# A change to a kernel

A Trainium2 kernel in raw Bass. Each change is traced through the code before it is run; then its result is given, and at the end why.

## The inputs

From the reference program:

~~~python
kernel_name = 'mk_adj_resnorm_d2_adj_r2_ad8b26'
_drawn_inputs = setup_inputs
def setup_inputs(seed: int=0):
    np.random.seed(seed)
    _w = jnp.asarray
    def _rec_inputs():
        import jax
        import jax.numpy as jnp
        _gk = jax.random.key(seed)
        x = -9.806e-05 + 1 * jax.random.normal(jax.random.fold_in(_gk, 1), (4096, 64), jnp.float32)
        _a = jax.random.bernoulli(jax.random.fold_in(_gk, 2), 0.000976562, (4096, 4096))
        _a = jnp.logical_or(_a, jnp.swapaxes(_a, -1, -2))
        _a = jnp.logical_or(_a, jnp.eye(4096, dtype=bool))
        adj = _a.astype(jnp.int32)
        return (x, adj)
    x, adj = _rec_inputs()
    def _L0_gnn_setup():
        import jax, jax.numpy as jnp
        import numpy as np
        ALPHA = 0.2
        NEG_BIG = -9000000000000000.0
        key = jax.random.key(seed)
        k1, k2, k3, k4, k5 = jax.random.split(key, 5)
        N, M, F_in, F_out = (4096, 4096, 64, 64)
        item_embs = jax.random.normal(k1, (N, F_in), dtype=jnp.float32)
        entity_embs = jax.random.normal(k2, (M, F_in), dtype=jnp.float32)
        adj = jax.random.randint(k3, (N, M), 0, 2, dtype=jnp.int32)
        W = jax.random.normal(k4, (F_in, F_out), dtype=jnp.float32)
        a = jax.random.normal(k5, (2 * F_out, 1), dtype=jnp.float32)
        return {'item_embs': item_embs, 'entity_embs': entity_embs, 'adj': adj, 'W': W, 'a': a}
    _L0_gnn_all = _L0_gnn_setup()
    _L0_gnn_in = {k: v for k, v in _L0_gnn_all.items() if k in ('entity_embs', 'W', 'a')}
    del _L0_gnn_all
    def _L1_gnn_setup():
        import jax, jax.numpy as jnp
        import numpy as np
        N = 6144
        IN_C = 64
        OUT_C = 64
        NEG_INF = -1000000000.0
        key = jax.random.key(seed)
        k1, k2, k3, k4 = jax.random.split(key, 4)
        x = jax.random.normal(k1, (N, IN_C), dtype=jnp.float32)
        edge_index = jax.random.randint(k2, (N, N), 0, 2, dtype=jnp.int32)
        weight_w = jax.random.normal(k3, (IN_C, OUT_C), dtype=jnp.float32) * (1.0 / np.sqrt(IN_C))
        weight_a = jax.random.normal(k4, (2 * OUT_C, 1), dtype=jnp.float32) * (1.0 / np.sqrt(OUT_C))
        bias = jnp.zeros((OUT_C,), dtype=jnp.float32)
        return {'x': x, 'edge_index': edge_index, 'weight_w': weight_w, 'weight_a': weight_a, 'bias': bias}
    _L1_gnn_all = _L1_gnn_setup()
    _L1_gnn_in = {k: v for k, v in _L1_gnn_all.items() if k in ('weight_w', 'weight_a', 'bias')}
    del _L1_gnn_all
    return {'x': x, 'adj': adj, 'L0_gnn_entity_embs': _L0_gnn_in['entity_embs'], 'L0_gnn_W': _L0_gnn_in['W'], 'L0_gnn_a': _L0_gnn_in['a'], 'L1_gnn_weight_w': _L1_gnn_in['weight_w'], 'L1_gnn_weight_a': _L1_gnn_in['weight_a'], 'L1_gnn_bias': _L1_gnn_in['bias']}
def setup_inputs(seed=0):
    import zlib
    import numpy as np
    out = dict(_drawn_inputs(seed))
    spreads = {'L1_gnn_bias': (0.0, 0.1)}
    factors = {}
    for name, (base, spread) in spreads.items():
        noise = np.random.default_rng([zlib.crc32(name.encode()), seed]).standard_normal(out[name].shape)
        drawn = base * np.exp(spread * noise) if base else spread * noise
        out[name] = jnp.asarray(drawn.astype(out[name].dtype))
    for name, factor in factors.items():
        out[name] = (out[name] * factor).astype(out[name].dtype)
    return out
~~~

## The kernel

This version passes the check below.

~~~python
from contextlib import ExitStack
import concourse.bass as bass
from concourse import mybir
F32 = mybir.dt.float32
BF16 = mybir.dt.bfloat16
FP8 = mybir.dt.float8e4
I8 = mybir.dt.int8
I32 = mybir.dt.int32
ALU = mybir.AluOpType
ACT = mybir.ActivationFunctionType
AX = mybir.AxisListType
P = 128
ALPHAS = (0.2, 0.01)
LN_EPS = 1e-5
ONE_AS_INT8, HALF_AS_INT8 = 56.0, 48.0
MASK_MARGIN = 60.0
WIDTHS = ((4, 8, 8, 8, 4), (2, 6, 8, 8, 6, 2))
SEEDS = ((16,22,22,10,0), (26, 22, 18, 10, 0, 0))
def build(nc, x, adj, E, W0, a0, W1, a1, bias, out):
    N, F = x.shape
    F1 = F + 1
    G = 32
    JT = N // P
    chunks = [(l, sum(w[:c]), w[c]) for l, w in enumerate(WIDTHS) for c in range(len(w))]
    NCH = len(chunks)
    NC = len(WIDTHS[0])
    assert all(sum(w) == JT for w in WIDTHS)
    RT = max(max(w) for w in WIDTHS)
    CW = RT * P
    HALF = N // 2
    Q = 4
    QW = N // Q
    BY_ACT = WIDTHS[0][0] + WIDTHS[0][1]
    AHEAD = 2 * (WIDTHS[0][0] + 2)
    EARLY_J = 10
    EARLY = 4
    LEAD = 1
    LAG = 2
    SETUP_AT = 5
    GT = 4
    PB = 3
    ZB = 3
    BANK = 512
    FIRSTS = (0, NC)
    LASTS = (NC - 1, NCH - 1)
    u_scr = nc.dram_tensor("u_row_scratch", [N], BF16, kind="Internal").ap()
    s_scr = nc.dram_tensor("S_rows_scratch", [2, N], F32, kind="Internal").ap()
    with ExitStack() as ctx:
        def sb(name, shape, dt=F32):
            return ctx.enter_context(nc.sbuf_tensor(name, shape, dt))
        def sem(name):
            return ctx.enter_context(nc.semaphore(name))
        v = sb("v", [P, JT, N], FP8)
        v_bytes = v[:, :, :].bitcast(I8)
        adj_in = sb("adj_in", [P, 2, HALF], I32)
        u_row = sb("u_row", [P, N], BF16)
        S_row = sb("S_row", [P, 2, CW])
        Pm = sb("Pm", [P, PB, CW])
        VE = sb("VE", [P, JT, F])
        X = sb("X", [P, JT, F])
        junk = sb("junk", [P, 2, 5 * N // 16], I8)
        D = sb("D", [P, 2, RT, P], BF16)
        identf = sb("identf", [P, P])
        identb = sb("identb", [P, P], BF16)
        o = sb("o", [P, RT, F1])
        tAB = sb("tAB", [P, RT * (F1 + F)])
        tA = tAB[:, 0:RT * F1].rearrange("p (r f) -> p r f", f=F1)
        tB = tAB[:, RT * F1:].rearrange("p (r f) -> p r f", f=F)
        acc_sums = tAB[:, 0:CW // 2]
        acc_dens = tAB[:, CW // 2:CW // 2 + 2 * P]
        wbc = sb("wbc", [P, 4, F])
        bias_bc = sb("bias_bc", [P, F])
        W1d = sb("W1d", [P, P])
        pick = sb("pick", [P, 4])
        ones = sb("ones", [P, G])
        onesb = sb("onesb", [P, P], BF16)
        totW = sb("totW", [P, F1])
        t_col = sb("t_col", [P, JT])
        s_col = sb("s_col", [P, JT])
        S_col = sb("S_col", [P, JT])
        tau_col = sb("tau_col", [P, JT])
        ntau_col = sb("ntau_col", [P, JT])
        ebias = sb("ebias", [P, 2, JT])
        uS = sb("uS", [P, 2, JT])
        rowsU = sb("rowsU", [JT, P], BF16)
        rowsS = sb("rowsS", [JT, P])
        um = sb("um", [P, RT, Q])
        um8, T8, a8, A8, g8 = (sb(n, [P, RT]) for n in ("um8", "T8", "a8", "A8", "g8"))
        flag = sb("flag", [P, 2, RT])
        rden, tot1, mean, tot2, var, rstd, mhalf = (
            sb(n, [P, RT]) for n in ("rden", "tot1", "mean", "tot2", "var", "rstd", "mhalf"))
        u_unit = sb("u_unit", [P, JT])
        g_unit = sb("g_unit", [P, JT])
        ext = sb("ext", [P, 3])
        g3 = sb("g3", [P, 3])
        uoff = sb("uoff", [P, 2])
        tmin, halfR, Alo1, Alo2, Alo, K = (sb(n, [P, 1]) for n in ("tmin", "halfR", "Alo1", "Alo2", "Alo", "K"))
        tanh_bias = sb("tanh_bias", [P, 1])
        acol = sb("acol", [F, 4])
        prod = Pm[:, 0:2, :].rearrange("p a b -> p (a b)").rearrange("p (n f) -> p n f", f=F)
        xprod = S_row[:, :, :].rearrange("p a b -> p (a b)").rearrange("p (n f) -> p n f", f=F)
        arep = tB[0:F, :, :].rearrange("p a b -> p (a b)").rearrange("p (k m) -> p k m", m=P)
        wraw = o[0:F, 0:2, 0:F]
        wT = tA[0:F, 0:2, 0:F]
        wabs = tA[:, 2, 0:F]
        colsum = tA[:, 7, 0:F]
        totrep = tAB[0:F, 0:P]
        zps = ctx.enter_context(nc.psum_tensor("zps", [P, ZB, CW], F32))
        acc = ctx.enter_context(nc.psum_tensor("acc", [P, 2, BANK], F32))
        w_loaded, b_loaded, e_loaded, x_loaded = sem("w_loaded"), sem("b_loaded"), sem("e_loaded"), sem("x_loaded")
        adj_landed = [sem("adj_landed0"), sem("adj_landed1")]
        S_landed = [sem("S_landed0"), sem("S_landed1")]
        u_landed = [sem(f"u_landed{c}") for c in range(NC)]
        scr_written, out_written = sem("scr_written"), sem("out_written")
        memsets, ident_done, identb_done = sem("memsets"), sem("ident_done"), sem("identb_done")
        arep_done, wT_turned, wT_saved = sem("arep_done"), sem("wT_turned"), sem("wT_saved")
        wbc_done, wbc_saved, pick_done = sem("wbc_done"), sem("wbc_saved"), sem("pick_done")
        W1d_loaded = sem("W1d_loaded")
        S_first_written = sem("S_first_written")
        S_first_landed = [sem("S_first_landed0"), sem("S_first_landed1")]
        xprod_done, udiag_done, uspread_done, u_saved = (
            sem(n) for n in ("xprod_done", "udiag_done", "uspread_done", "u_saved"))
        ext_done, g3_done, ebias_done = sem("ext_done"), sem("g3_done"), sem("ebias_done")
        uS_ready, uS_turned, rows_saved = sem("uS_ready"), sem("uS_turned"), sem("rows_saved")
        colsum_done, tot_done, totrep_saved = sem("colsum_done"), sem("tot_done"), sem("totrep_saved")
        totW_done, totW_saved = sem("totW_done"), sem("totW_saved")
        tanh_done, compared, max_done, D_ready = sem("tanh_done"), sem("compared"), sem("max_done"), sem("D_ready")
        turned, z_done, exp_done, pv_done = sem("turned"), sem("z_done"), sem("exp_done"), sem("pv_done")
        seed_done = sem("seed_done")
        acc_saved, proj_done, o_saved = sem("acc_saved"), sem("proj_done"), sem("o_saved")
        flag_added, rden_done, min_done, elu_done = sem("flag_added"), sem("rden_done"), sem("min_done"), sem("elu_done")
        y_done, tot1_done, sq_done, tot2_done = sem("y_done"), sem("tot1_done"), sem("sq_done"), sem("tot2_done")
        rstd_done, new_done = sem("rstd_done"), sem("new_done")
        sprod_done, tprod_done = sem("sprod_done"), sem("tprod_done")
        dve_chain, pool_chain = sem("dve_chain"), sem("pool_chain")
        block = ctx.enter_context(nc.Block())
        def layer(C):
            return chunks[C][0]
        def R(C):
            return chunks[C][2]
        def xcols(C):
            return slice(chunks[C][1], chunks[C][1] + chunks[C][2])
        def rows(C):
            return slice(chunks[C][1] * P, (chunks[C][1] + chunks[C][2]) * P)
        def written(event):
            return 32 * min(event, NC - 1) + 16 * (event == NC)
        def early(q):
            n = chunks[NC - 1][1]
            if q == Q - 1:
                return slice(n * P, N)
            return slice(q * n // (Q - 1) * P, (q + 1) * n // (Q - 1) * P)
        def u_of(q):
            return [c for c in range(NC) if early(q).start < rows(c).stop and rows(c).start < early(q).stop]
        users = []
        for C in range(NCH):
            for J in range(JT):
                if C in FIRSTS:
                    users += [("totals", layer(C))] * (J == 2) + [("totals W", layer(C))] * (J == 5)
                else:
                    users += [("sums", C - 1)] * (J == 4) + [("rows", C - 1)] * (J == 22 and layer(C) == 0)
                users += [("step", JT * C + J)]
            if C in LASTS:
                users += [("sums", C)]
                if layer(C) == 0:
                    users += [("u", C), ("rows", C)]
        place = {user: n for n, user in enumerate(users)}
        def buf(what, number):
            return place[what, number] % ZB
        def wait_buf(eng, what, number):
            n = place[what, number]
            if n >= ZB:
                what, number = users[n - ZB]
                eng.wait_ge({"step": exp_done, "sums": o_saved, "rows": rows_saved, "totals": totrep_saved,
                             "totals W": totW_saved, "u": u_saved}[what],
                            {"rows": number + 2, "u": JT // GT + 1}.get(what, number + 1))
        seeded_steps = set()
        for C in range(NCH):
            may = []
            for k in range(JT * C, JT * (C + 1)):
                what, number = users[place["step", k] - ZB] if place["step", k] >= ZB else (None, None)
                if what == "step" and R(number // JT) >= R(C):
                    may.append(k)
            n = SEEDS[layer(C)][C - FIRSTS[layer(C)]]
            seeded_steps |= {k for i, k in enumerate(may) if (i + 1) * n // len(may) > i * n // len(may)}
        def seeded(k):
            return k in seeded_steps
        def seeds(k):
            return sum(seeded(i) for i in range(k))
        def wait_v(eng, H):
            if H < 2 * BY_ACT:
                eng.wait_ge(tanh_done, H + 1)
            else:
                eng.wait_ge(compared, H + 1 - 2 * BY_ACT)
        def wait_S(eng, C):
            if C < 2:
                eng.wait_ge(S_first_landed[C], 16)
            else:
                eng.wait_ge(S_landed[C % 2], 16 * (C // 2))
        def group_tiles(C):
            return 2 if R(C) > 4 else 1
        def pieces_before(C):
            return Q * sum(R(c) for c in range(C))
        def u_bank(g):
            z = g // 2 % 2 if g < JT // GT else buf("u", NC - 1)
            return zps[:, z, g % 2 * BANK:(g % 2 + 1) * BANK]
        def udiag(g):
            return D[:, g // 2 % 2, g % 2 * GT:(g % 2 + 1) * GT, :]
        def stored(C):
            return 16 * (C - NC + 1)
        def z_work(k):
            return 0.0 if seeded(k) else 0.1 + 0.118 * R(k // JT)
        pieces_at = {}
        for C in range(NCH):
            if C == NC:
                first, end, n = JT * C - JT + EARLY_J, JT * C, (Q - 2) * R(C)
                pieces = [(C, i, i % R(C), i // R(C)) for i in range(n)]
            elif C not in FIRSTS:
                first, end, n = JT * (C - 1) - EARLY * (C - 1 not in FIRSTS), JT * C - EARLY, Q * R(C)
                pieces = [(C, i, i // Q, i % Q) for i in range(n)]
            else:
                continue
            weight = 1.5 if BY_ACT <= chunks[C][1] and layer(C) == 0 else 1.0
            share = (sum(z_work(k) for k in range(first, end)) + weight * n) / (end - first)
            done = 0.0
            for k in range(first, end):
                done += z_work(k)
                while pieces and (done + weight / 2 < share * (k + 1 - first) or k == end - 1):
                    pieces_at.setdefault(k, []).append(pieces.pop(0))
                    done += weight
        convert_at = {}
        for k in range(JT * (NC - 1)):
            for C, _, r, q in pieces_at.get(k, []):
                H = 2 * (chunks[C][1] + r) + q // 2
                if q % 2 == 0 and H >= AHEAD:
                    convert_at.setdefault(max(0, k - LEAD), []).append(H)
        def chain(eng, sem_, count):
            def link(ins):
                count[0] += 1
                ins.then_inc(sem_, 1)
                eng.wait_ge(sem_, count[0])
            return link
        @block.sync
        def _(sp):
            def load_half(H):
                if H >= 2:
                    wait_v(sp, H - 2)
                sp.dma_start(adj_in[:, H % 2, :], adj[H // 2 * P:(H // 2 + 1) * P, H % 2 * HALF:(H % 2 + 1) * HALF])\
                    .then_inc(adj_landed[H % 2], 16)
            def load_S(C):
                if C >= 2:
                    sp.wait_ge(z_done, JT * (C - 1) - seeds(JT * (C - 1)))
                    sp.wait_ge(seed_done, seeds(JT * (C - 1)))
                sp.dma_start(S_row[:, C % 2, 0:R(C) * P], s_scr[layer(C):layer(C) + 1, rows(C)]
                             .broadcast_to([P, R(C) * P])).then_inc(S_landed[C % 2], 16)
            def store_rows(C):
                sp.wait_ge(rows_saved, C + 2)
                if C < NC - 1:
                    sp.dma_start(u_scr[rows(C)].rearrange("(n m) -> n m", m=P), rowsU[0:R(C), :])\
                        .then_inc(scr_written, 16)
                sp.dma_start(s_scr[1, rows(C)].rearrange("(n m) -> n m", m=P), rowsS[0:R(C), :])\
                    .then_inc(scr_written, 16)
            def load_u(C):
                sp.dma_start(u_row[:, rows(C)], u_scr[rows(C)].rearrange("(one n) -> one n", one=1)
                             .broadcast_to([P, R(C) * P])).then_inc(u_landed[C], 16)
            def store_out(C):
                sp.wait_ge(new_done, C + 1)
                sp.dma_start(out[rows(C), :].rearrange("(r p) f -> p r f", p=P), tB[:, 0:R(C), :])\
                    .then_inc(out_written, 16)
            sp.dma_start(wraw[:, 0, :], W0).then_inc(w_loaded, 16)
            for k in range(2):
                sp.dma_start(acol[:, k:k + 1], a0[k * F:(k + 1) * F, :]).then_inc(w_loaded, 16)
            sp.dma_start(VE[:, :, :], E.rearrange("(n p) f -> p n f", p=P)).then_inc(e_loaded, 16)
            for H in range(AHEAD):
                load_half(H)
            for C in range(NCH):
                for J in range(JT):
                    for H in convert_at.get(JT * C + J, []):
                        load_half(H)
                if C == NC - 1:
                    sp.wait_ge(max_done, pieces_before(NC))
                    sp.wait_ge(scr_written, written(NC - 2))
                    for c in range(NC - 2):
                        load_u(c)
                    load_S(NC)
                    store_rows(NC - 2)
                    sp.wait_ge(scr_written, written(NC - 1))
                    load_u(NC - 2)
                    store_rows(NC - 1)
                    sp.wait_ge(scr_written, written(NC))
                    load_S(NC + 1)
                elif 1 <= C < NC:
                    store_rows(C - 1)
                    load_S(C + 1)
                elif NC < C < NCH - 1:
                    load_S(C + 1)
                if C > NC:
                    store_out(C - 1)
            store_out(NCH - 1)
            sp.wait_ge(out_written, stored(NCH - 1))
        def epilogue(eng, ns, link, C, sums=None, squares=None, inverse=None, scores=None):
            n = R(C)
            b3 = [P, n, F]
            xs = X[:, xcols(C), :]
            h, tAf, tBf = o[:, 0:n, 0:F], tA[:, 0:n, 0:F], tB[:, 0:n, :]
            def per_row(t):
                return t.unsqueeze(2).broadcast_to(b3)
            def per_feature(t):
                return t.unsqueeze(1).broadcast_to(b3)
            eng.wait_ge(totW_saved, layer(C) + 1)
            eng.wait_ge(proj_done, C + 1)
            eng.wait_ge(D_ready, C + 1)
            link(ns.tensor_tensor(tA[:, 0:n, :], flag[:, C % 2, 0:n].unsqueeze(2).broadcast_to([P, n, F1]),
                                  totW[:, :].unsqueeze(1).broadcast_to([P, n, F1]), ALU.mult))
            eng.wait_ge(o_saved, C + 1)
            ns.tensor_tensor(o[:, 0:n, :], o[:, 0:n, :], tA[:, 0:n, :], ALU.add).then_inc(flag_added, 1)
            if C in LASTS:
                reciprocal(C)
            eng.wait_ge(rden_done, C + 1)
            link(ns.tensor_tensor(h, h, per_row(rden[:, 0:n]), ALU.mult))
            if C == 0:
                eng.wait_ge(x_loaded, 16)
            link(ns.tensor_tensor(tBf, h, xs, ALU.add))
            if layer(C) == 0:
                ns.tensor_scalar(tAf, tBf, 0.0, -3.0e38, ALU.min, ALU.max).then_inc(min_done, 1)
                eng.wait_ge(min_done, C + 1)
                link(ns.tensor_tensor(tBf, tBf, tAf, ALU.subtract))
                link(ns.tensor_tensor(tBf, tBf, xs, ALU.add))
                eng.wait_ge(elu_done, C + 1)
                link(ns.tensor_scalar(h, h, 1.0, -1.0, ALU.mult, ALU.add))
                ns.tensor_tensor(tBf, tBf, h, ALU.add).then_inc(y_done, 1)
            else:
                if C == NC:
                    eng.wait_ge(b_loaded, 16)
                ns.tensor_tensor(tBf, tBf, per_feature(bias_bc[:, :]), ALU.add).then_inc(y_done, 1)
            if C in LASTS:
                sums(C)
            eng.wait_ge(tot1_done, C + 1)
            link(ns.tensor_scalar(mean[:, 0:n], tot1[:, 0:n], -1.0 / F, 0.0, ALU.mult, ALU.add))
            link(ns.tensor_tensor(tBf, tBf, per_row(mean[:, 0:n]), ALU.add))
            ns.tensor_tensor(tAf, tBf, tBf, ALU.mult).then_inc(sq_done, 1)
            (squares if C in LASTS else inverse)(C)
            eng.wait_ge(rstd_done, C + 1)
            ns.tensor_tensor(xs if layer(C) == 0 else tBf, tBf, per_row(rstd[:, 0:n]), ALU.mult).then_inc(new_done, 1)
            if layer(C) == 0:
                eng.wait_ge(new_done, C + 1)
                ns.tensor_tensor(tAf, xs, per_feature(wbc[:, 2, :]), ALU.mult).then_inc(sprod_done, 1)
                ns.tensor_tensor(tBf, xs, per_feature(wbc[:, 3, :]), ALU.mult).then_inc(tprod_done, 1)
                if C in LASTS:
                    scores(C)
        def reciprocal(C):
            nc.vector.wait_ge(flag_added, C + 1)
            nc.vector.reciprocal(rden[:, 0:R(C)], o[:, 0:R(C), F]).then_inc(rden_done, 1)
        @block.gpsimd
        def _(pool):
            link = chain(pool, pool_chain, [0])
            g = nc.gpsimd
            g.memset(identf[:, :], 0.0).then_inc(ident_done, 1)
            g.memset(W1d[:, :], 0.0).then_inc(memsets, 1)
            g.memset(totW[:, F:F1], float(N)).then_inc(memsets, 1)
            g.memset(ones[:, :], 1.0).then_inc(memsets, 1)
            g.memset(onesb[:, :], 1.0).then_inc(memsets, 1)
            for tiles, byte, value in ((slice(0, BY_ACT), ONE_AS_INT8, 1.0), (slice(BY_ACT, JT), HALF_AS_INT8, 0.5)):
                g.memset(u_unit[:, tiles], 1.0 / byte).then_inc(memsets, 1)
                g.memset(g_unit[:, tiles], 1.0 / value).then_inc(memsets, 1)
            g.memset(mhalf[:, :], -0.5).then_inc(memsets, 1)
            pool.wait_ge(ident_done, 1)
            g.affine_select(out=identf[:, :], in_=identf[:, :], compare_op=ALU.not_equal, fill=1.0,
                            base=0, pattern=[[-1, P]], channel_multiplier=1).then_inc(ident_done, 1)
            def inverse(C):
                pool.wait_ge(tot2_done, C + 1)
                link(g.tensor_scalar(var[:, 0:R(C)], tot2[:, 0:R(C)], 1.0 / F, LN_EPS, ALU.mult, ALU.add))
                g.tensor_tensor(rstd[:, 0:R(C)], var[:, 0:R(C)], mhalf[:, 0:R(C)], ALU.pow).then_inc(rstd_done, 1)
            def extremes(l):
                pool.wait_ge(ext_done, l + 1)
                g.partition_all_reduce(g3[:, :], ext[:, :], P, bass.bass_isa.ReduceOp.max).then_inc(g3_done, 1)
            pool.wait_ge(wbc_saved, 1)
            pool.wait_ge(x_loaded, 16)
            g.tensor_tensor(xprod, X[:, :, :], wbc[:, 0, :].unsqueeze(1).broadcast_to([P, JT, F]), ALU.mult)\
                .then_inc(xprod_done, 1)
            extremes(0)
            pool.wait_ge(rows_saved, 1)
            pool.dma_start(s_scr[0, :].rearrange("(n m) -> n m", m=P), rowsS[:, :]).then_inc(S_first_written, 16)
            pool.wait_ge(S_first_written, 16)
            for C in range(2):
                pool.dma_start(S_row[:, C, 0:R(C) * P], s_scr[0:1, rows(C)].broadcast_to([P, R(C) * P]))\
                    .then_inc(S_first_landed[C], 16)
            pool.wait_ge(memsets, 5)
            for C in range(NCH):
                if C in LASTS:
                    inverse(C)
                else:
                    epilogue(pool, g, link, C, inverse=inverse)
                if C == NC - 1:
                    extremes(1)
        @block.scalar
        def _(act):
            a = nc.scalar
            act.dma_start(wraw[:, 1, :], W1).then_inc(w_loaded, 16)
            for k in range(2):
                act.dma_start(acol[:, 2 + k:3 + k], a1[k * F:(k + 1) * F, :]).then_inc(w_loaded, 16)
            act.dma_start(X[:, :, :], x.rearrange("(n p) f -> p n f", p=P)).then_inc(x_loaded, 16)
            act.wait_ge(memsets, 1)
            for half in range(2):
                act.dma_start(W1d[half * F:(half + 1) * F, half * F:(half + 1) * F], W1).then_inc(W1d_loaded, 16)
            act.dma_start(bias_bc[:, :], bias.rearrange("(one f) -> one f", one=1).broadcast_to([P, F]))\
                .then_inc(b_loaded, 16)
            def convert(H):
                act.wait_ge(adj_landed[H % 2], 16 * (H // 2 + 1))
                a.activation(v[:, H // 2, H % 2 * HALF:(H % 2 + 1) * HALF], adj_in[:, H % 2, :], ACT.Tanh,
                             bias=tanh_bias[:, :], scale=40.0, saturate=False).then_inc(tanh_done, 1)
            def save_rows(C):
                act.wait_ge(uS_turned, C + 2)
                if C:
                    act.wait_ge(scr_written, written(C))
                else:
                    act.wait_ge(S_first_written, 16)
                if C < NC - 1:
                    a.activation(rowsU[0:R(C), :], zps[0:R(C), buf("rows", C), 0:P], ACT.Copy)
                a.activation(rowsS[0:R(C), :], zps[0:R(C), buf("rows", C), BANK:BANK + P], ACT.Copy)\
                    .then_inc(rows_saved, 1)
            def save_u(g, sl):
                act.wait_ge(uspread_done, g + 1)
                a.activation(u_row[:, sl], u_bank(g)[:, 0:sl.stop - sl.start], ACT.Copy).then_inc(u_saved, 1)
            def save_totals(l):
                act.wait_ge(tot_done, l + 1)
                a.activation(totrep, zps[0:F, buf("totals", l), 0:1].broadcast_to([F, P]), ACT.Copy)\
                    .then_inc(totrep_saved, 1)
            def save_totals_W(l):
                act.wait_ge(totW_done, l + 1)
                if l:
                    act.wait_ge(flag_added, NC)
                a.activation(totW[:, 0:F], zps[:, buf("totals W", l), 0:F], ACT.Copy)\
                    .then_inc(totW_saved, 1)
            def save_acc(C):
                act.wait_ge(pv_done, JT * (C + 1))
                if 1 <= C <= NC:
                    act.wait_ge(uS_ready, C + 1)
                if C > NC:
                    act.wait_ge(out_written, stored(C - 1))
                w, n = R(C) // 2 * P, group_tiles(C)
                a.activation(acc_sums[:, 0:w], acc[:, 0, 0:w], ACT.Copy)
                groups = R(C) // n * G
                a.activation(acc_dens[0:groups, 0:n * P], acc[0:groups, 1, 0:n * P], ACT.Copy)\
                    .then_inc(acc_saved, 1)
            def save_o(C):
                act.wait_ge(proj_done, C + 1)
                if C:
                    act.wait_ge(new_done, C)
                h, n = R(C) // 2, group_tiles(C)
                groups = R(C) // n
                z = zps[:, buf("sums", C), :]
                for s in range(2):
                    a.activation(o[:, s * h:(s + 1) * h, 0:F], z[:, 0:h * P]
                                 .rearrange("p (r s f) -> p s r f", s=2, f=F)[:, s], ACT.Copy)
                a.activation(o[:, 0:R(C), F].rearrange("p (q r) -> p r q", r=n),
                             z[:, BANK:BANK + 4 * n].rearrange("p (r q) -> p r q", q=4)[:, :, 0:groups],
                             ACT.Copy).then_inc(o_saved, 1)
            def elu_exp(C):
                act.wait_ge(min_done, C + 1)
                a.activation(o[:, 0:R(C), 0:F], tA[:, 0:R(C), 0:F], ACT.Exp).then_inc(elu_done, 1)
            act.wait_ge(identb_done, 1)
            for H in range(SETUP_AT):
                convert(H)
            for g in range(JT // GT):
                save_u(g, slice(g * GT * P, (g + 1) * GT * P))
            for H in range(SETUP_AT, AHEAD):
                convert(H)
            for C in range(NCH):
                act.wait_ge(ebias_done, 3 * (layer(C) + 1))
                wait_S(act, C)
                for J in range(JT):
                    k = JT * C + J
                    if C not in FIRSTS:
                        if J == 2:
                            save_acc(C - 1)
                        if J == 5:
                            save_o(C - 1)
                        if J == 10 and layer(C) == 0:
                            elu_exp(C - 1)
                        if J == 23 and layer(C) == 0:
                            save_rows(C - 1)
                    elif J == 3:
                        save_totals(layer(C))
                    elif J == 6:
                        save_totals_W(layer(C))
                    for H in convert_at.get(JT * C + J, []):
                        if H < 2 * BY_ACT:
                            convert(H)
                    if J + 1 < JT and seeded(k + 1):
                        wait_buf(act, "step", k + 1)
                        a.activation(zps[:, buf("step", k + 1), 0:R(C) * P], S_row[:, C % 2, 0:R(C) * P], ACT.Relu,
                                     bias=ntau_col[:, J + 1:J + 2]).then_inc(seed_done, 1)
                    if seeded(k):
                        act.wait_ge(turned, k + 1)
                    else:
                        act.wait_ge(z_done, k + 1 - seeds(k))
                    if k >= PB:
                        act.wait_ge(pv_done, k - PB + 1)
                    a.activation(Pm[:, k % PB, 0:R(C) * P], zps[:, buf("step", k), 0:R(C) * P], ACT.Exp,
                                 bias=ebias[:, int(seeded(k)), J:J + 1])\
                        .then_inc(exp_done, 1)
                if C in LASTS:
                    save_acc(C)
                    save_o(C)
                    if layer(C) == 0:
                        elu_exp(C)
                        act.wait_ge(max_done, pieces_before(NC))
                        save_u(JT // GT, rows(C))
                        save_rows(C)
        @block.vector
        def _(dve):
            link = chain(dve, dve_chain, [0])
            d = nc.vector
            d.memset(tanh_bias[:, :], -20.0).then_inc(identb_done, 1)
            dve.wait_ge(w_loaded, 96)
            for k in range(4):
                ins = d.tensor_copy(arep[:, k, :], acol[:, k:k + 1].broadcast_to([F, P]))
                ins.then_inc(arep_done, 1)
            dve.wait_ge(ident_done, 2)
            d.tensor_copy(identb[:, :], identf[:, :]).then_inc(identb_done, 1)
            for q in range(4):
                last = d.tensor_copy(pick[:, q:q + 1], identf[:, q * G:q * G + 1])
            last.then_inc(pick_done, 1)
            dve.wait_ge(wT_turned, 1)
            d.tensor_copy(wT, zps[0:F, 0:2, 0:F]).then_inc(wT_saved, 1)
            dve.wait_ge(wbc_done, 1)
            d.tensor_copy(wbc[:, :, :], zps[:, 1, BANK:BANK + 4 * F].rearrange("p (k f) -> p k f", f=F))\
                .then_inc(wbc_saved, 1)
            dve.wait_ge(wbc_saved, 1)
            dve.wait_ge(e_loaded, 16)
            link(d.tensor_tensor(prod, VE[:, :, :], wbc[:, 1, :].unsqueeze(1).broadcast_to([P, JT, F]), ALU.mult))
            link(d.tensor_reduce(t_col[:, :], prod, AX.X, ALU.add))
            dve.wait_ge(xprod_done, 1)
            link(d.tensor_reduce(s_col[:, :], xprod, AX.X, ALU.add))
            def scalars(l):
                al = ALPHAS[l]
                link(d.tensor_reduce(ext[:, 0:1], t_col[:, :], AX.X, ALU.max))
                link(d.tensor_reduce(ext[:, 1:2], t_col[:, :], AX.X, ALU.min))
                link(d.tensor_reduce(ext[:, 2:3], s_col[:, :], AX.X, ALU.min))
                d.tensor_scalar(ext[:, 1:3], ext[:, 1:3], -1.0, None, ALU.mult).then_inc(ext_done, 1)
                if l == 0:
                    d.tensor_scalar(uS[:, 1, :], s_col[:, :], -(1.0 - al), None, ALU.mult).then_inc(uS_ready, 1)
                link(d.tensor_scalar(S_col[:, :], s_col[:, :], -(1.0 - al), None, ALU.mult))
                link(d.tensor_scalar(tau_col[:, :], t_col[:, :], 1.0 - al, None, ALU.mult))
                dve.wait_ge(g3_done, l + 1)
                link(d.tensor_scalar(tmin[:, :], g3[:, 1:2], -1.0, None, ALU.mult))
                if l == 0:
                    link(d.tensor_scalar(uoff[:, 0:1], g3[:, 1:2], 1.0, None, ALU.add))
                link(d.tensor_tensor(halfR[:, :], g3[:, 0:1], g3[:, 1:2], ALU.add))
                link(d.tensor_scalar(halfR[:, :], halfR[:, :], 0.5, MASK_MARGIN, ALU.mult, ALU.add))
                link(d.tensor_scalar(Alo1[:, :], g3[:, 2:3], -(1.0 - al), None, ALU.mult))
                link(d.scalar_tensor_tensor(Alo2[:, :], g3[:, 0:1], -al, Alo1[:, :], ALU.mult, ALU.add))
                link(d.scalar_tensor_tensor(Alo[:, :], g3[:, 0:1], -1.0, Alo2[:, :], ALU.mult, ALU.min))
                link(d.tensor_tensor(K[:, :], Alo[:, :], halfR[:, :], ALU.subtract))
                if l:
                    dve.wait_ge(exp_done, JT * NC)
                d.tensor_scalar(ntau_col[:, :], t_col[:, :], al - 1.0, None, ALU.mult).then_inc(ebias_done, 1)
                d.tensor_scalar(ebias[:, 0, :], t_col[:, :], al, K[:, 0:1], ALU.mult, ALU.add).then_inc(ebias_done, 1)
                d.tensor_scalar(ebias[:, 1, :], t_col[:, :], K[:, 0:1], None, ALU.add).then_inc(ebias_done, 1)
            def column_totals(l):
                V = (VE, X)[l]
                d.tensor_reduce(colsum, V[:, :, :].rearrange("p n f -> p f n"), AX.X, ALU.add).then_inc(colsum_done, 1)
            def compare(H):
                dve.wait_ge(adj_landed[H % 2], 16 * (H // 2 + 1))
                d.tensor_scalar(v[:, H // 2, H % 2 * HALF:(H % 2 + 1) * HALF], adj_in[:, H % 2, :], 0.0, 0.5,
                                ALU.is_gt, ALU.subtract, saturate=False).then_inc(compared, 1)
            def row_max(C, n, r, q):
                at = pieces_before(C) + n
                rt = chunks[C][1] + r
                cols = slice(q * QW, (q + 1) * QW)
                if layer(C) == 0:
                    wait_v(dve, 2 * rt + q // 2)
                if C == 0:
                    dve.wait_ge(u_saved, (q + 1) * QW // (GT * P))
                if C == NC:
                    cols = early(q)
                    for c in u_of(q):
                        if c < NC - 1:
                            dve.wait_ge(u_landed[c], 16)
                        else:
                            dve.wait_ge(u_saved, JT // GT + 1)
                if at >= 2:
                    dve.wait_ge(max_done, at - 1)
                d.tensor_tensor_reduce(out=junk[:, at % 2, 0:cols.stop - cols.start],
                                       in0=v_bytes[:, rt, cols], in1=u_row[:, cols], scale=1.0, scalar=-3.0e38,
                                       op0=ALU.mult, op1=ALU.max, accum_out=um[:, r, q:q + 1]).then_inc(max_done, 1)
            def diagonals(C):
                l, xc = layer(C), xcols(C)
                al = ALPHAS[l]
                n = R(C)
                um8_, T_, a_, A_, g_ = (b[:, 0:n] for b in (um8, T8, a8, A8, g8))
                dve.wait_ge(max_done, pieces_before(C + 1))
                link(d.tensor_reduce(um8_, um[:, 0:n, :], AX.X, ALU.max))
                link(d.tensor_tensor(T_, um8_, u_unit[:, xc], ALU.mult))
                link(d.tensor_scalar(T_, T_, uoff[:, l:l + 1], tmin[:, 0:1], ALU.subtract, ALU.max))
                link(d.scalar_tensor_tensor(a_, T_, -al, S_col[:, xc], ALU.mult, ALU.subtract))
                link(d.scalar_tensor_tensor(A_, T_, -1.0, a_, ALU.mult, ALU.min))
                link(d.scalar_tensor_tensor(g_, A_, K[:, 0:1], g_unit[:, xc], ALU.subtract, ALU.mult))
                if C >= 2:
                    dve.wait_ge(flag_added, C - 1)
                    dve.wait_ge(turned, JT * (C - 1))
                link(d.tensor_scalar(flag[:, C % 2, 0:n], um8_, 0.0, 1.0, ALU.is_lt, ALU.mult))
                for r in range(n):
                    last = d.tensor_scalar(D[:, C % 2, r, :], identb[:, :], g8[:, r:r + 1], None, ALU.mult)
                last.then_inc(D_ready, 1)
            def spread_u(g, u, n):
                if g >= GT:
                    dve.wait_ge(uspread_done, g - GT + 1)
                d.tensor_tensor(udiag(g)[:, 0:n, :], identb[:, :].unsqueeze(1).broadcast_to([P, n, P]),
                                u.unsqueeze(2).broadcast_to([P, n, P]), ALU.mult).then_inc(udiag_done, 1)
            def sums(C):
                dve.wait_ge(y_done, C + 1)
                d.tensor_reduce(tot1[:, 0:R(C)], tB[:, 0:R(C), :], AX.X, ALU.add).then_inc(tot1_done, 1)
            def squares(C):
                dve.wait_ge(sq_done, C + 1)
                d.tensor_reduce(tot2[:, 0:R(C)], tA[:, 0:R(C), 0:F], AX.X, ALU.add).then_inc(tot2_done, 1)
            def scores(C):
                xc = xcols(C)
                dve.wait_ge(sprod_done, C + 1)
                link(d.tensor_reduce(s_col[:, xc], tA[:, 0:R(C), 0:F], AX.X, ALU.add))
                dve.wait_ge(tprod_done, C + 1)
                link(d.tensor_reduce(t_col[:, xc], tB[:, 0:R(C), :], AX.X, ALU.add))
                dve.wait_ge(uS_turned, C + 1)
                d.tensor_scalar(uS[:, 0, 0:R(C)], t_col[:, xc], uoff[:, 1:2], None, ALU.add)
                d.tensor_scalar(uS[:, 1, 0:R(C)], s_col[:, xc], -(1.0 - ALPHAS[1]), None, ALU.mult)\
                    .then_inc(uS_ready, 1)
            scalars(0)
            link(d.tensor_scalar(uS[:, 0, :], t_col[:, :], uoff[:, 0:1], None, ALU.add))
            for g in range(JT // GT):
                spread_u(g, uS[:, 0, g * GT:(g + 1) * GT], GT)
            dve.wait_ge(uS_turned, 1)
            d.tensor_copy(rowsS[:, :], acc[0:JT, 1, 0:P]).then_inc(rows_saved, 1)
            link(d.scalar_tensor_tensor(wabs, wbc[:, 3, :], -1.0, wbc[:, 3, :], ALU.mult, ALU.max))
            link(d.tensor_reduce(uoff[:, 1:2], wabs, AX.X, ALU.add))
            link(d.tensor_scalar(uoff[:, 1:2], uoff[:, 1:2], float(F) ** 0.5, 1.0, ALU.mult, ALU.add))
            dve.wait_ge(memsets, 9)
            for n in range(Q * R(0)):
                row_max(0, n, n // Q, n % Q)
            diagonals(0)
            for C in range(NCH):
                wait_S(dve, C)
                nxt = C + 1
                for J in range(JT):
                    k = JT * C + J
                    if C not in FIRSTS:
                        if J == 7:
                            reciprocal(C - 1)
                        if J == 13:
                            sums(C - 1)
                        if J == 17:
                            squares(C - 1)
                        if J == 21 and layer(C) == 0:
                            scores(C - 1)
                    if not seeded(k):
                        dve.wait_ge(turned, k + 1)
                        z = zps[:, buf("step", k), 0:R(C) * P]
                        d.scalar_tensor_tensor(z, S_row[:, C % 2, 0:R(C) * P], tau_col[:, J:J + 1], z,
                                               ALU.max, ALU.add).then_inc(z_done, 1)
                    if J == 1 and C in FIRSTS:
                        column_totals(layer(C))
                    for H in convert_at.get(JT * C + J, []):
                        if H >= 2 * BY_ACT:
                            compare(H)
                    if J == JT - EARLY and nxt < NCH and nxt != NC:
                        diagonals(nxt)
                    for piece in pieces_at.get(k, []):
                        row_max(*piece)
                if C == NC - 1:
                    for n in range((Q - 2) * R(NC), (Q - 1) * R(NC)):
                        row_max(NC, n, n % R(NC), n // R(NC))
                    epilogue(dve, d, link, C, sums, squares, None, scores)
                    dve.wait_ge(uS_ready, NC + 1)
                    spread_u(JT // GT, uS[:, 0, 0:R(C)], R(C))
                    scalars(1)
                    for n in range((Q - 1) * R(NC), Q * R(NC)):
                        row_max(NC, n, n % R(NC), n // R(NC))
                    diagonals(NC)
                if C == NCH - 1:
                    epilogue(dve, d, link, C, sums, squares)
        @block.tensor
        def _(pe):
            t = nc.tensor
            pe.wait_ge(w_loaded, 96)
            pe.wait_ge(ident_done, 2)
            for l in range(2):
                last = t.transpose(zps[0:F, l, 0:F], wraw[:, l, :], identf[0:F, 0:F])
            last.then_inc(wT_turned, 1)
            pe.wait_ge(arep_done, 4)
            pe.wait_ge(wT_saved, 1)
            for k in range(4):
                last = t.matmul(zps[:, 1, BANK + k * F:BANK + (k + 1) * F], arep[:, k, :], wT[:, k // 2, :],
                                start=True, stop=True)
            last.then_inc(wbc_done, 1)
            def turn_rows(C):
                pe.wait_ge(uS_ready, C + 2)
                wait_buf(pe, "rows", C)
                z, n = buf("rows", C), R(C)
                if C < NC - 1:
                    t.transpose(zps[0:n, z, 0:P], uS[:, 0, 0:n], identf[:, :])
                t.transpose(zps[0:n, z, BANK:BANK + P], uS[:, 1, 0:n], identf[:, :]).then_inc(uS_turned, 1)
            def spread_u(g, n):
                pe.wait_ge(udiag_done, g + 1)
                if g == JT // GT:
                    wait_buf(pe, "u", NC - 1)
                elif g >= GT:
                    pe.wait_ge(u_saved, g - GT + 1)
                t.matmul(u_bank(g)[:, 0:n * P], onesb[:, :], udiag(g)[:, 0:n, :].rearrange("p n m -> p (n m)"),
                         start=True, stop=True).then_inc(uspread_done, 1)
            def totals(l):
                pe.wait_ge(colsum_done, l + 1)
                wait_buf(pe, "totals", l)
                t.matmul(zps[0:F, buf("totals", l), 0:1], colsum, ones[:, 0:1], start=True, stop=True)\
                    .then_inc(tot_done, 1)
            def totals_W(l):
                pe.wait_ge(totrep_saved, l + 1)
                wait_buf(pe, "totals W", l)
                t.matmul(zps[:, buf("totals W", l), 0:F], totrep, (identf, W1d)[l][0:F, 0:F],
                         start=True, stop=True).then_inc(totW_done, 1)
            def project(C):
                pe.wait_ge(acc_saved, C + 1)
                wait_buf(pe, "sums", C)
                z = buf("sums", C)
                for r in range(R(C) // 2):
                    t.matmul(zps[:, z, r * P:(r + 1) * P], acc_sums[:, r * P:(r + 1) * P],
                             (identf, W1d)[layer(C)][:, :], start=True, stop=True)
                n, groups = group_tiles(C), R(C) // group_tiles(C)
                for r in range(n):
                    last = t.matmul(zps[:, z, BANK + r * 4:BANK + r * 4 + groups],
                                    acc_dens[0:groups * G, r * P:(r + 1) * P], pick[0:groups * G, 0:groups],
                                    start=True, stop=True)
                last.then_inc(proj_done, 1)
            def product(k):
                C, J = k // JT, k % JT
                if J == 0:
                    if C == 0:
                        pe.wait_ge(rows_saved, 1)
                    else:
                        pe.wait_ge(acc_saved, C)
                pe.wait_ge(exp_done, k + 1)
                V, w = (VE, X)[layer(C)], R(C) // 2 * P
                first, end = J == 0, J == JT - 1
                for s in range(2):
                    t.matmul(acc[s * F:(s + 1) * F, 0, 0:w], V[:, J, :], Pm[:, k % PB, s * w:(s + 1) * w],
                             start=first, stop=end)
                w = group_tiles(C) * P
                for q in range(R(C) * P // w):
                    last = t.matmul(acc[q * G:(q + 1) * G, 1, 0:w], ones[:, :],
                                    Pm[:, k % PB, q * w:(q + 1) * w], start=first, stop=end)
                last.then_inc(pv_done, 1)
            pe.wait_ge(uS_ready, 1)
            t.transpose(acc[0:JT, 1, 0:P], uS[:, 1, 0:JT], identf[:, :]).then_inc(uS_turned, 1)
            pe.wait_ge(memsets, 5)
            pe.wait_ge(pick_done, 1)
            pe.wait_ge(W1d_loaded, 32)
            pe.wait_ge(wbc_saved, 1)
            for g in range(JT // GT):
                spread_u(g, GT)
            pe.wait_ge(u_saved, JT // GT)
            for C in range(NCH):
                pe.wait_ge(D_ready, C + 1)
                for J in range(JT):
                    k = JT * C + J
                    if C not in FIRSTS:
                        if J == 4:
                            project(C - 1)
                        if J == 22 and layer(C) == 0:
                            turn_rows(C - 1)
                    elif J == 2:
                        totals(layer(C))
                    elif J == 5:
                        totals_W(layer(C))
                    if seeded(k):
                        pe.wait_ge(seed_done, seeds(k) + 1)
                    else:
                        wait_buf(pe, "step", k)
                    for r in range(R(C)):
                        last = t.matmul(zps[:, buf("step", k), r * P:(r + 1) * P],
                                        v[:, chunks[C][1] + r, J * P:(J + 1) * P], D[:, C % 2, r, :],
                                        start=(r * P % BANK == 0 and not seeded(k)), stop=True,
                                        skip_group_check=True)
                    last.then_inc(turned, 1)
                    if k - LAG >= JT * FIRSTS[layer(C)]:
                        product(k - LAG)
                if C in LASTS:
                    for k in range(JT * (C + 1) - LAG, JT * (C + 1)):
                        product(k)
                    project(C)
                    if layer(C) == 0:
                        spread_u(JT // GT, R(C))
                        turn_rows(C)
_INS = ["x", "adj", "L0_gnn_entity_embs", "L0_gnn_W", "L0_gnn_a", "L1_gnn_weight_w", "L1_gnn_weight_a", "L1_gnn_bias"]
def kernel(**inputs):
    import numpy as _np
    import concourse.bacc as _bacc
    from concourse.bass_utils import run_bass_kernel_spmd as _run
    nc = _bacc.Bacc("TRN2", target_bir_lowering=False, num_devices=1)
    arrays, args = {}, []
    for name in _INS:
        a = _np.ascontiguousarray(inputs[name])
        arrays[f"in_{name}"] = a
        args.append(nc.dram_tensor(f"in_{name}", a.shape, mybir.dt.from_np(a.dtype), kind="ExternalInput").ap())
    out = nc.dram_tensor("out", inputs["x"].shape, F32, kind="ExternalOutput").ap()
    build(nc, *args, out)
    r = _run(nc, [arrays], core_ids=[0])
    return r.results[0]["out"]
~~~

## The check

Each version is built for the chip and then run in the instruction-level simulator with its race detector on. The run must end, and the outputs must be finite and agree with the reference within bounds. A version can fail by a data race, a semaphore race, a deadlock, NaN or inf, wrong values, a read of memory that it has not written, or a refusal by the build. The simulator fills memory that was never written with NaN and refuses most reads of bytes that still belong to an earlier tile.

## Change 1, to the kernel above

~~~diff
--- before.py
+++ after.py
@@ -15,7 +15,7 @@
 ONE_AS_INT8, HALF_AS_INT8 = 56.0, 48.0
 MASK_MARGIN = 60.0
 WIDTHS = ((4, 8, 8, 8, 4), (2, 6, 8, 8, 6, 2))
-SEEDS = ((16,22,22,10,0), (26, 22, 18, 10, 0, 0))
+SEEDS = ((24,30,30,16,0), (26, 22, 18, 10, 0, 0))
 def build(nc, x, adj, E, W0, a0, W1, a1, bias, out):
     N, F = x.shape
     F1 = F + 1
~~~

### Trace

1. The diff has one hunk. `SEEDS[0]` goes from (16,22,22,10,0) to (24,30,30,16,0). It feeds `n` in the loop that fills `seeded_steps`. That set steers `seeds(k)`, `z_work`, `pieces_at`, `convert_at`, the waits on `seed_done` and `z_done`, the ScalarE Relu into `zps`, and the `start` flag of the turning matmuls. No shape, bank or name is new.

2. Candidates for chunk 0 (R=4). The users run s0, s1, totals, s2, s3, s4, totals W, s5 and so on. With ZB=3, s4 follows totals and s7 follows totals W. So `may` = 2, 3, 5, 6, 8..31, which is 28 entries. n=24 is below 28, so i=0 gives 24//28=0 and step 2 is not picked. 24 steps are seeded and none has J=0.

3. Chunk 1 (R=8, k=32..63). Steps 32, 33 and 34 follow chunk 0 steps with R=4, which fails `R(number // JT) >= R(C)`. "sums" sits before 36, so 38 follows it in its buffer; "rows" sits before 54, so 56 follows it. `may` = 35..63 less 38 and 56, which is 27 entries. n=30 exceeds 27, so `(i + 1) * n // len(may) > i * n // len(may)` holds for every i and all 27 are seeded. The first is 35, with J=3. seeds(64)=24+27=51.

4. Chunk 2 (R=8, k=64..95). Step 64's buffer was used by step 61, with R=8, so 64 is a candidate. Steps 70 (after sums) and 88 (after rows) are not. `may` has 30 entries and n=30, so i=0 gives 30//30=1 > 0 and step 64 is picked. With the old n=22, i=0 gave 22//30=0, so it was not.

5. Does anyone seed step 64, where J=0? The only Relu is under `if J + 1 < JT and seeded(k + 1)`. At k=63, J+1=32 fails. At k=64 the Relu issued is for step 65. Step 64 is therefore marked seeded and never gets its Relu.

6. Effect on PE at k=64: it waits `seed_done >= seeds(64)+1 = 52`. ScalarE's 52nd increment is the Relu for 65, whose `wait_buf` needs `exp_done` 63 and is met. PE passes and runs step 64 with `start` false. The bits are still set from step 61, so by the Trainium skill's PSUM page the matmul adds onto the stale step 61 contents. That gives wrong numbers in step 64. Is it also a data race? The Exp of 61 finished before `exp_done` reached 63, and PE is behind the Relu of 65 through `seed_done`, so the buffer accesses are ordered.

7. The lag persists. PE at 65 needs 53. ScalarE finishes Exp 64 after `turned` 65, then at J=1 issues the Relu for 66, giving 53. PE at 66 needs 54, from the Relu for 67. Each step is released by its successor's Relu, which ScalarE issues before waiting on `turned` for the current one. So 65..68 go through; PE at 68 needs 51+4+1=56, which the Relu for 69 supplies.

8. At 69 the successor is 70, which is unseeded. PE needs `seeds(69)+1` = 51+5+1 = 57, since 64..68 count as five. ScalarE has issued 51 plus the Relus for 65, 66, 67, 68 and 69, so 56. At k=69 ScalarE issues no Relu for 70 and reaches `act.wait_ge(turned, k + 1)`, that is 70. Only PE's step 69 raises `turned` to 70. PE waits for 57 and ScalarE waits for 70, and no other engine increments either semaphore.

9. Could other work release it? ScalarE's queue is in order, so the Relu for 71 stays behind the Exp of 69. VectorE at 70 waits `turned` 71, which also stalls. The circle is closed on every schedule.

10. Remaining places. Chunk 3 (R=8, n=16) is below its candidate count, so its first candidate is skipped. Chunk 4 has n=0. Layer 1 is unchanged. In step 64 a pair that is an edge both in the stale tile and in the new one could give a very large exponent and an inf in `Pm`; such pairs are rare at this adjacency density, and no output is written before the stop. The `z_done` counts agree between VectorE and ScalarE, since both use `seeded(k)`.

11. Weighing: the stale accumulation in step 64 comes earlier, but, short of an inf, it shows only in outputs that are never reached. The certain failure is the stop at k=69 between `seed_done` 57 and `turned` 70. The forecast is a deadlock, with an inf along the way as the lesser possibility.

Verdict before the run: it deadlocks (chance of passing: 2 in 100).

### Result

The version deadlocked.

~~~text
DeadlockException: Deadlock detected!
simulate(): machine quiescent with 46 timeline(s) still parked — deadlock:
  core 0 I-157: parked on SemWait { wait: SyncWait { sync_type: semaphore, id: 144, ant_name: Some("compared"), wait_mode: sem_ge_imm, wait_value: Some(23), wait_reg: None }, receive_overhead_ns: 0 }
  core 0 I-2711: parked on SemWait { wait: SyncWait { sync_type: semaphore, id: 147, ant_name: Some("turned"), wait_mode: sem_ge_imm, wait_value: Some(71), wait_reg: None }, receive_overhead_ns: 7 }
  core 0 I-317: parked on SemWait { wait: SyncWait { sync_type: semaphore, id: 156, ant_name: Some("rden_done"), wait_mode: sem_ge_imm, wait_value: Some(2), wait_reg: None }, receive_overhead_ns: 35 }
  core 0 I-4862: parked on SemWait { wait: SyncWait { sync_type: semaphore, id: 151, ant_name: Some("seed_done"), wait_mode: sem_ge_imm, wait_value: Some(57), wait_reg: None }, receive_overhead_ns: 29 }
[cut]
~~~

## Trying a fix

Steps 4, 5 and 8 hold: I-4862 at `seed_done` 57 is TensorE's step 69, one Relu short because step 64 is marked seeded; I-2711 at `turned` 71 is VectorE's step 70. The selection must never pick J=0, whatever `n`.

~~~diff
--- before.py
+++ after.py
@@ -182,5 +182,6 @@
                     may.append(k)
             n = SEEDS[layer(C)][C - FIRSTS[layer(C)]]
-            seeded_steps |= {k for i, k in enumerate(may) if (i + 1) * n // len(may) > i * n // len(may)}
+            seeded_steps |= {k for i, k in enumerate(may)
+                             if k % JT and (i + 1) * n // len(may) > i * n // len(may)}
         def seeded(k):
             return k in seeded_steps
~~~

Only step 64 leaves the set, since chunks 3 and 8 already skip their first candidates. `seeds(69)+1` becomes 56, which the Relus for 65 to 69 supply, and step 64 runs with `start` true and a VectorE pass. The denser seeding still moves `pieces_at` and `convert_at` and was never run past step 69. A hidden fault in those orders is possible, but recounted waits all point to earlier work, so a pass is likely. Chance of passing: 88 in 100.

The patched version passed the check.

The run confirms that the circle at step 69 is gone and that the denser seeding completes under the check; the patched version was not run on a chip. The patch cures the fault, since `k % JT` drops exactly the one step that had no Relu; that step now takes the ordinary waits of an unseeded step. It gives up one requested seed in chunk 2, 29 of 30. Chunk 1 still asks for 30 and gets its 27 candidates.

## Why change 1 failed

The rule comes from the code: every wait count needs its increment, so `seeds(k)` may count only steps for which ScalarE issues a Relu, and its look-ahead never crosses a chunk's start. Before the change no guard kept J=0 out. Where J=0 was a candidate, it was left out only because that chunk's `n` was below `len(may)`, so that the first candidate's quotient was 0. The same circular wait would hang a chip.

The trace in hindsight. The forecast was right. Steps 4 and 5 decided it, step 8 derived the count that the message prints, and step 9 closed the circle; these steps hold. The stale accumulation of step 6 is a second fault in the code, but no run shows its values; the inf of step 10 is also not shown by a run. The patched version has neither, because its step 64 is unseeded, so PE uses `wait_buf` and `start` true.

To carry over. When a tuning count picks steps out of a candidate list, compare it with the list's length for each chunk. At equality or above the first candidate is picked too, so check that the look-ahead producer, here `seeded(k + 1)` under `J + 1 < JT`, can serve a chunk's step J=0.
